# Tensor-engine filler matmuls in the slots of the second attention, with a bank argument added to `keep_busy`

A Trainium2 kernel in raw Bass, reviewed for correctness before it was run.

## The reference

~~~python
import numpy as np
import jax
import jax.numpy as jnp
def _softmax(x, axis=-1):
    return jax.nn.softmax(x, axis=axis)
def _gelu(x):
    return jax.nn.gelu(x, approximate=True)
def _silu(x):
    return jax.nn.silu(x)
def _sigmoid(x):
    return jax.nn.sigmoid(x)
def _layernorm(x, axis=-1, eps=1e-05):
    m = jnp.mean(x, axis=axis, keepdims=True)
    v = jnp.var(x, axis=axis, keepdims=True)
    return (x - m) / jnp.sqrt(v + eps)
def _scatter_add(tgt, idx, src, axis=0):
    return tgt.at[idx].add(src)
def _segment_sum(src, seg, n):
    return jax.ops.segment_sum(src, seg, n)
kernel_name = 'mk_hybrid_d1_jaxref_r8_488964'
def setup_inputs(seed: int=0):
    np.random.seed(seed)
    _w = jnp.asarray
    def _L0_attn_a_setup():
        import jax, jax.numpy as jnp
        import numpy as np
        EPS = 1e-05
        NUM_HEADS = 16
        def _linear_attention(x, Wq, Wk, Wv, Wo, bo):
            B, L, E = x.shape
            H = NUM_HEADS
            D = E // H
            q = (x @ Wq.T).reshape(B, L, H, D)
            k = (x @ Wk.T).reshape(B, L, H, D)
            v = (x @ Wv.T).reshape(B, L, H, D)
            phi_q = jax.nn.elu(q) + 1.0
            phi_k = jax.nn.elu(k) + 1.0
            pq = jnp.moveaxis(phi_q, 1, 0)
            pk = jnp.moveaxis(phi_k, 1, 0)
            vt = jnp.moveaxis(v, 1, 0)
            S0 = jnp.zeros((B, H, D, D), x.dtype)
            z0 = jnp.zeros((B, H, D), x.dtype)
            def step(carry, inp):
                S, z = carry
                pq_t, pk_t, v_t = inp
                S = S + pk_t[..., :, None] * v_t[..., None, :]
                z = z + pk_t
                num = jnp.einsum('bhd,bhde->bhe', pq_t, S)
                den = jnp.sum(pq_t * z, axis=-1, keepdims=True) + EPS
                return ((S, z), num / den)
            (_, _), out = jax.lax.scan(step, (S0, z0), (pq, pk, vt))
            out = jnp.moveaxis(out, 0, 1).reshape(B, L, E)
            return out @ Wo.T + bo
        key = jax.random.key(seed)
        ks = jax.random.split(key, 6)
        B, L, E = (4, 512, 128)
        s = 1.0 / np.sqrt(E)
        return {'x': jax.random.normal(ks[0], (B, L, E), jnp.float32), 'Wq': jax.random.normal(ks[1], (E, E), jnp.float32) * s, 'Wk': jax.random.normal(ks[2], (E, E), jnp.float32) * s, 'Wv': jax.random.normal(ks[3], (E, E), jnp.float32) * s, 'Wo': jax.random.normal(ks[4], (E, E), jnp.float32) * s, 'bo': jnp.zeros((E,), jnp.float32)}
    _L0_attn_a_in = _L0_attn_a_setup()
    def _L0_attn_b_setup():
        import jax, jax.numpy as jnp
        import numpy as np
        B, N, D_MODEL, H = (4, 256, 128, 16)
        key = jax.random.key(seed)
        k1, k2, k3 = jax.random.split(key, 3)
        x = jax.random.normal(k1, (B, N, D_MODEL), dtype=jnp.float32)
        Wqkv = jax.random.normal(k2, (3 * D_MODEL, D_MODEL), dtype=jnp.float32) * 0.02
        bqkv = jnp.zeros((3 * D_MODEL,), dtype=jnp.float32)
        Wo = jax.random.normal(k3, (D_MODEL, D_MODEL), dtype=jnp.float32) * 0.02
        bo = jnp.zeros((D_MODEL,), dtype=jnp.float32)
        return {'x': x, 'Wqkv': Wqkv, 'bqkv': bqkv, 'Wo': Wo, 'bo': bo}
    _L0_attn_b_in = _L0_attn_b_setup()
    def _L0_ffn_setup():
        import jax, jax.numpy as jnp
        import numpy as np
        B, S, D = (1, 256, 128)
        E, F = (16, 128)
        NG, TKG, K = (4, 2, 4)
        NSH = 2
        SCALE = 2.5
        STD = 0.02
        EPG = E // NG
        def _route(x_flat, router_w, bias):
            logits = x_flat.astype(jnp.float32) @ router_w.T
            scores = jax.nn.sigmoid(logits)
            s = scores + bias[None, :]
            sg = s.reshape(-1, NG, EPG)
            group_score = jax.lax.top_k(sg, 2)[0].sum(-1)
            gidx = jax.lax.top_k(group_score, TKG)[1]
            gmask = jnp.sum(jax.nn.one_hot(gidx, NG, dtype=jnp.float32), axis=1) > 0
            emask = jnp.repeat(gmask, EPG, axis=1)
            masked = jnp.where(emask, s, -1.0)
            topk_idx = jax.lax.top_k(masked, K)[1]
            tw = jnp.take_along_axis(scores, topk_idx, axis=1)
            tw = tw / (tw.sum(-1, keepdims=True) + 1e-20)
            tw = tw * SCALE
            return (topk_idx, tw)
        key = jax.random.key(seed)
        ks = jax.random.split(key, 8)
        return {'hidden_states': jax.random.normal(ks[0], (B, S, D), jnp.float32), 'router_w': jax.random.normal(ks[1], (E, D), jnp.float32) * STD, 'bias': jnp.zeros((E,), jnp.float32), 'gate_w': jax.random.normal(ks[2], (E, D, F), jnp.float32) * STD, 'up_w': jax.random.normal(ks[3], (E, D, F), jnp.float32) * STD, 'down_w': jax.random.normal(ks[4], (E, F, D), jnp.float32) * STD, 'sh_gate_w': jax.random.normal(ks[5], (D, NSH * F), jnp.float32) * STD, 'sh_up_w': jax.random.normal(ks[6], (D, NSH * F), jnp.float32) * STD, 'sh_down_w': jax.random.normal(ks[7], (NSH * F, D), jnp.float32) * STD}
    _L0_ffn_in = _L0_ffn_setup()
    _d = {'L0_attn_a_x': _L0_attn_a_in['x'], 'L0_attn_a_Wq': _L0_attn_a_in['Wq'], 'L0_attn_a_Wk': _L0_attn_a_in['Wk'], 'L0_attn_a_Wv': _L0_attn_a_in['Wv'], 'L0_attn_a_Wo': _L0_attn_a_in['Wo'], 'L0_attn_a_bo': _L0_attn_a_in['bo'], 'L0_attn_b_Wqkv': _L0_attn_b_in['Wqkv'], 'L0_attn_b_bqkv': _L0_attn_b_in['bqkv'], 'L0_attn_b_Wo': _L0_attn_b_in['Wo'], 'L0_attn_b_bo': _L0_attn_b_in['bo'], 'L0_ffn_router_w': _L0_ffn_in['router_w'], 'L0_ffn_bias': _L0_ffn_in['bias'], 'L0_ffn_gate_w': _L0_ffn_in['gate_w'], 'L0_ffn_up_w': _L0_ffn_in['up_w'], 'L0_ffn_down_w': _L0_ffn_in['down_w'], 'L0_ffn_sh_gate_w': _L0_ffn_in['sh_gate_w'], 'L0_ffn_sh_up_w': _L0_ffn_in['sh_up_w'], 'L0_ffn_sh_down_w': _L0_ffn_in['sh_down_w']}
    _x0 = _d['L0_attn_a_x']
    _d['L0_attn_a_x'] = jax.random.normal(jax.random.fold_in(jax.random.key(seed), 1), (8, 256, 128), dtype=_x0.dtype)
    del _x0
    return _d
def reference(L0_attn_a_x, L0_attn_a_Wq, L0_attn_a_Wk, L0_attn_a_Wv, L0_attn_a_Wo, L0_attn_a_bo, L0_attn_b_Wqkv, L0_attn_b_bqkv, L0_attn_b_Wo, L0_attn_b_bo, L0_ffn_router_w, L0_ffn_bias, L0_ffn_gate_w, L0_ffn_up_w, L0_ffn_down_w, L0_ffn_sh_gate_w, L0_ffn_sh_up_w, L0_ffn_sh_down_w):
    def _L0_attn_a_ref(x, Wq, Wk, Wv, Wo, bo):
        import jax, jax.numpy as jnp
        import numpy as np
        EPS = 1e-05
        NUM_HEADS = 16
        def _linear_attention(x, Wq, Wk, Wv, Wo, bo):
            B, L, E = x.shape
            H = NUM_HEADS
            D = E // H
            q = (x @ Wq.T).reshape(B, L, H, D)
            k = (x @ Wk.T).reshape(B, L, H, D)
            v = (x @ Wv.T).reshape(B, L, H, D)
            phi_q = jax.nn.elu(q) + 1.0
            phi_k = jax.nn.elu(k) + 1.0
            pq = jnp.moveaxis(phi_q, 1, 0)
            pk = jnp.moveaxis(phi_k, 1, 0)
            vt = jnp.moveaxis(v, 1, 0)
            S0 = jnp.zeros((B, H, D, D), x.dtype)
            z0 = jnp.zeros((B, H, D), x.dtype)
            def step(carry, inp):
                S, z = carry
                pq_t, pk_t, v_t = inp
                S = S + pk_t[..., :, None] * v_t[..., None, :]
                z = z + pk_t
                num = jnp.einsum('bhd,bhde->bhe', pq_t, S)
                den = jnp.sum(pq_t * z, axis=-1, keepdims=True) + EPS
                return ((S, z), num / den)
            (_, _), out = jax.lax.scan(step, (S0, z0), (pq, pk, vt))
            out = jnp.moveaxis(out, 0, 1).reshape(B, L, E)
            return out @ Wo.T + bo
        return _linear_attention(x, Wq, Wk, Wv, Wo, bo)
    def _L0_attn_b_ref(x, Wqkv, bqkv, Wo, bo):
        import jax, jax.numpy as jnp
        import numpy as np
        B, N, D_MODEL, H = (4, 256, 128, 16)
        b, n, _ = x.shape
        qkv = x @ Wqkv.T + bqkv
        qkv = qkv.reshape(b, n, H, -1).transpose(0, 2, 1, 3)
        q, k, v = jnp.split(qkv, 3, axis=-1)
        scale = k.shape[-1] ** 0.5
        scores = jnp.einsum('bhqd,bhkd->bhqk', q, k) / scale
        attn = jax.nn.softmax(scores, axis=-1)
        out = jnp.einsum('bhqk,bhkd->bhqd', attn, v)
        out = out.transpose(0, 2, 1, 3).reshape(b, n, -1)
        return out @ Wo.T + bo
    def _L0_ffn_ref(hidden_states, router_w, bias, gate_w, up_w, down_w, sh_gate_w, sh_up_w, sh_down_w):
        import jax, jax.numpy as jnp
        import numpy as np
        B, S, D = (1, 256, 128)
        E, F = (16, 128)
        NG, TKG, K = (4, 2, 4)
        NSH = 2
        SCALE = 2.5
        STD = 0.02
        EPG = E // NG
        def _route(x_flat, router_w, bias):
            logits = x_flat.astype(jnp.float32) @ router_w.T
            scores = jax.nn.sigmoid(logits)
            s = scores + bias[None, :]
            sg = s.reshape(-1, NG, EPG)
            group_score = jax.lax.top_k(sg, 2)[0].sum(-1)
            gidx = jax.lax.top_k(group_score, TKG)[1]
            gmask = jnp.sum(jax.nn.one_hot(gidx, NG, dtype=jnp.float32), axis=1) > 0
            emask = jnp.repeat(gmask, EPG, axis=1)
            masked = jnp.where(emask, s, -1.0)
            topk_idx = jax.lax.top_k(masked, K)[1]
            tw = jnp.take_along_axis(scores, topk_idx, axis=1)
            tw = tw / (tw.sum(-1, keepdims=True) + 1e-20)
            tw = tw * SCALE
            return (topk_idx, tw)
        x = hidden_states.reshape(-1, D)
        topk_idx, tw = _route(x, router_w, bias)
        combine = (jax.nn.one_hot(topk_idx, E, dtype=tw.dtype) * tw[..., None]).sum(1)
        h = jnp.einsum('td,edf->etf', x, gate_w)
        u = jnp.einsum('td,edf->etf', x, up_w)
        y = jnp.einsum('etf,efd->etd', jax.nn.silu(h) * u, down_w)
        routed = jnp.einsum('etd,te->td', y, combine)
        sh = jax.nn.silu(x @ sh_gate_w) * (x @ sh_up_w) @ sh_down_w
        return (routed + sh).reshape(hidden_states.shape)
    x = L0_attn_a_x
    x = x + _L0_attn_a_ref(_layernorm(x, axis=-1), L0_attn_a_Wq, L0_attn_a_Wk, L0_attn_a_Wv, L0_attn_a_Wo, L0_attn_a_bo)
    x = x + _L0_ffn_ref(_layernorm(x, axis=-1), L0_ffn_router_w, L0_ffn_bias, L0_ffn_gate_w, L0_ffn_up_w, L0_ffn_down_w, L0_ffn_sh_gate_w, L0_ffn_sh_up_w, L0_ffn_sh_down_w)
    x = x + _L0_attn_b_ref(_layernorm(x, axis=-1), L0_attn_b_Wqkv, L0_attn_b_bqkv, L0_attn_b_Wo, L0_attn_b_bo)
    x = x + _L0_ffn_ref(_layernorm(x, axis=-1), L0_ffn_router_w, L0_ffn_bias, L0_ffn_gate_w, L0_ffn_up_w, L0_ffn_down_w, L0_ffn_sh_gate_w, L0_ffn_sh_up_w, L0_ffn_sh_down_w)
    return x
_drawn_inputs = setup_inputs
def setup_inputs(seed=0):
    import zlib
    import numpy as np
    out = dict(_drawn_inputs(seed))
    spreads = {'L0_attn_a_bo': (0.0, 0.1),
     'L0_attn_b_bqkv': (0.0, 0.434),
     'L0_attn_b_bo': (0.0, 0.1),
     'L0_ffn_bias': (0.0, 0.558)}
    factors = {'L0_attn_b_Wqkv': 7.571,
     'L0_ffn_router_w': 6.006,
     'L0_ffn_gate_w': 4.028,
     'L0_ffn_up_w': 3.983,
     'L0_ffn_down_w': 4.014,
     'L0_ffn_sh_gate_w': 3.547,
     'L0_ffn_sh_up_w': 3.482,
     'L0_ffn_sh_down_w': 3.498}
    for name, (base, spread) in spreads.items():
        noise = np.random.default_rng([zlib.crc32(name.encode()), seed]).standard_normal(out[name].shape)
        drawn = base * np.exp(spread * noise) if base else spread * noise
        out[name] = jnp.asarray(drawn.astype(out[name].dtype))
    for name, factor in factors.items():
        out[name] = (out[name] * factor).astype(out[name].dtype)
    return out
~~~

## The kernel before

This version passed the check below.

Parts that the change does not touch are left out, as marked.

~~~python
import concourse.bass as bass
from concourse import mybir
from contextlib import ExitStack
CBUFS = 4
class NormSems:
    def __init__(self, sem, prefix, shifted):
        if shifted:
            self.nb = sem(prefix + "nb")
        self.st = sem(prefix + "st")
        self.mv = sem(prefix + "mv")
        self.ve = sem(prefix + "ve")
        self.rs = sem(prefix + "rs")
        self.xn = sem(prefix + "xn")
        self.xt = sem(prefix + "xt")
        self.xs = sem(prefix + "xs")
        self.xl = sem(prefix + "xl")
class AttentionSems:
    def __init__(self, sem, prefix, k, rows_read):
        self.lo = sem(prefix + "lo")
        self.qw = sem(prefix + "qw")
        self.qr = rows_read
        self.xv = sem(prefix + "xv")
# ... lines 23 to 72 left out
def hybrid_block(nc, ins, out):
    f32 = mybir.dt.float32
    f32r = mybir.dt.float32r
    ALU = mybir.AluOpType
    ACT = mybir.ActivationFunctionType
    AX = mybir.AxisListType
    (x_in, wq_a, wk_a, wv_a, wo_a, bo_a, wqkv_b, bqkv_b, wo_b, bo_b,
     router_w, router_bias, gate_w, up_w, down_w, sh_gate, sh_up, sh_down) = ins
    P = 128
    BATCH, SEQ, DM = x_in.shape
    TOKENS = BATCH * SEQ
    TILES = TOKENS // P
    CT = 4
    CHUNK = CT * P
    CHUNKS = TILES // CT
    H = 16
    HD = DM // H
    HG = 4
    BPC = CHUNK // SEQ
    SLOTS = HG * BPC
    EXPERTS = router_w.shape[0]
    SHARED = 2
    UNITS = EXPERTS + SHARED
    GROUPS, TOP_GROUPS, TOP_K = 4, 2, 4
    EPG = EXPERTS // GROUPS
    ROUTE_SCALE = 2.5
    LN_EPS = 1e-5
    DEN_EPS = 1e-5
    SOFTMAX_SCALE = float(HD) ** -0.5
    BIG = 3e38
    PIECES, UPP = 6, 3
# ... lines 104 to 106 left out
    with ctx:
        def sb(name, shape, dt=f32):
            return ctx.enter_context(nc.sbuf_tensor(name, shape, dt))
        def sem(name):
            return ctx.enter_context(nc.semaphore(name))
        X = sb("X", [P, TILES, DM])
        XH = sb("XH", [P, TOKENS], f32r)
        XL = sb("XL", [P, TOKENS], f32r)
        CB = sb("CB", [EXPERTS, TOKENS])
        PQ = sb("PQ", [P, CHUNK])
        CS = sb("CS", [P, CBUFS, CHUNK])
        WH = sb("WH", [P, UNITS, 3, P], f32r)
        WL = sb("WL", [P, UNITS, 3, P], f32r)
        stage = sb("stage", [P, 2, UPP, 3, P])
        QS = sb("QS", [P, HG, CHUNK], f32r)
        KS = sb("KS", [P, HG, CHUNK], f32r)
        Q2 = sb("Q2", [P, 2, SEQ], f32r)
        PT = sb("PT", [P, 2, 4, CHUNK])
        V = sb("V", [P, 2, CT, H, 32])
        PHI = sb("PHI", [P, 2, CHUNK])
        HP = sb("HP", [P, 2, CHUNK], f32r)
        OTS = sb("OTS", [P, CHUNK])
        OTOK = sb("OTOK", [P, CT, DM])
        OTT = sb("OTT", [P, CHUNK])
        XN = sb("XN", [P, CT, DM])
        XS = sb("XS", [P, CHUNK])
        XV = sb("XV", [P, CHUNK])
        MEXP = sb("MEXP", [P, 2, 2, P])
        MASK = sb("MASK", [P, P])
        nat = stage[:, 0, :, :, :].rearrange("p a b c -> p (a b) c")
        QKR = [OTT[:, 0:DM], XS[:, 0:DM]]
        QKH = sb("QKH", [P, 2, DM], f32r)
        QKL = sb("QKL", [P, 2, DM], f32r)
        WQH = sb("WQH", [P, 2, DM], f32r)
        WQL = sb("WQL", [P, 2, DM], f32r)
        WV = sb("WV", [P, 2, DM])
        WO = sb("WO", [P, 2, DM])
        RT = sb("RT", [P, EXPERTS])
        BO = sb("BO", [P, 2, DM])
        BV = sb("BV", [P, H, HD])
        RB = sb("RB", [P, EXPERTS])
        BROW = OTS[0:1, 0:3 * DM]
        SROW = CB[0:1, 0:2 * DM].rearrange("p (w x) -> p w x", w=2)
        BIAS = sb("BIAS", [P, 2])
        EIGHTH = sb("EIGHTH", [P, 1])
        HEADS = sb("HEADS", [P, HG])
        ident = sb("ident", [P, P])
        STT_ = sb("LNST", [P, CT, 6])
        MV = sb("MV", [P, CT, 2])
        VE = sb("VE", [P, CT])
        RS = sb("RS", [P, CT])
        RM = sb("RM", [P, CT])
        NB = sb("NB", [P, CT])
        NEG = sb("NEG", [P, CT])
# ... lines 161 to 164 left out
        NH = sb("NH", [P, CT])
        EPS = sb("EPS", [P, CT])
        ONE = sb("ONE", [P, 1])
# ... lines 168 to 170 left out
        SUMS = sb("SUMS", [P, 4])
        SUM_EPS = sb("SUM_EPS", [P, 1])
        RDEN = sb("RDEN", [P, CT, 4])
        TH64 = sb("TH64", [P, TILES, EXPERTS])
        SC = sb("SC", [P, CT, EXPERTS])
        SB8 = sb("SB8", [P, CT * GROUPS, 8])
        TOP = sb("TOP", [P, CT * GROUPS, 8])
        HALF = sb("HALF", [P, 1])
        RSCALE = sb("RSCALE", [P, CT])
        pool_junk = sb("pool_junk", [P, 1])
        T1 = sb("T1", [P, CT * GROUPS])
        GE = sb("GE", [P, CT, GROUPS + 8 - TOP_GROUPS])
        GM = sb("GM", [P, CT, 8])
        GR = sb("GR", [P, CT, GROUPS + 8 - TOP_GROUPS])
        GMK = sb("GMK", [P, CT, GROUPS])
        T4 = sb("T4", [P, CT, EXPERTS])
        ME = sb("ME", [P, CT, EXPERTS + 8 - TOP_K])
        EM = sb("EM", [P, CT, 8])
        ER = sb("ER", [P, CT, EXPERTS + 8 - TOP_K])
        W = sb("W", [P, CT, EXPERTS])
        SM = sb("SM", [P, CT])
        SME = sb("SME", [P, CT])
        RSM = sb("RSM", [P, CT])
        C = sb("C", [P, CT, EXPERTS])
        combine = nc.dram_tensor("combine_rows", [2, EXPERTS, TOKENS], f32).ap()
        spread = nc.dram_tensor("head_rows", [2, 2, H, 4, HD, CHUNK], f32).ap()
        READ_A = 2 * 16 * (CHUNKS - 1)
        TH = PT[:, 0, 0:2, :]
        AB = PT[:, 0, 2:4, :]
        GG = PT[:, 1, 0:3, :]
        KX = CS
        PK = HP[:, 0, :].bitcast(f32)
        GH = QS[:, 1:4, :]
        GL = KS[:, 1:4, :]
        S4 = ctx.enter_context(nc.psum_tensor("bank0123", [P, 4, 512], f32))
        BANK = [S4[:, i, :] for i in range(4)]
        BANK += [ctx.enter_context(nc.psum_tensor(f"bank{i}", [P, 512], f32)) for i in range(4, 8)]
        S = BANK[0:4]
        OT, PJ, MT, TP = BANK[4:8]
        G = [BANK[0], BANK[1], BANK[4]]
        U = [BANK[2], BANK[3], BANK[5]]
        BLOCKS = RDEN
        TP0 = [OT, TP, TP, TP]
        Y = BANK[6]
# ... lines 215 to 237 left out
        LN = [NormSems(sem, f"ln{k}_", k != 2) for k in range(4)]
        s_rows_read = [sem(f"head_rows{j}_loaded") for j in range(4)]
        AT = [AttentionSems(sem, f"at{k}_", k, s_rows_read) for k in range(2)]
        s_row_buffer = [sem(f"combine_row{i}_loaded") for i in range(CBUFS)]
        FF = [ExpertSems(sem, f"ff{k}_", s_row_buffer) for k in range(2)]
# ... lines 243 to 259 left out
        LAST_PAIR = 0
        ITEMS = SLOTS * CHUNKS
        PAIRS = ITEMS // 2
        LOADED = [0, 1, 2, 3, 5, 4]
        WEIGHT_ORDER = [UPP * p + i for p in LOADED for i in range(UPP)]
        PIECE_SLOTS = [9, 9, 10, 10, 11, 11, 14, 15, 16, 16, 17, 17, 24, 24, 25]
        PIECE_UNITS = {8: 15, 10: 16, 12: 17}
        POOL_ROUTE_SLOTS = [{23: (0,), 26: (2,), 28: (3,), 30: (5,), 32: (7,)},
                            {27: (0,), 28: (2,), 29: (3,), 31: (5,), 32: (7,)}]
        DVE_ROUTE_SLOTS = [{24: (1,), 25: (8,), 27: (2, 3), 29: (4, 5), 31: (6,)},
# ... lines 270 to 275 left out
        LINKS = 18
        WEIGHTS_SLOT = [34, 34]
        ROUTER_SLOT = [22, 26]
        def router_bank(k, c):
            return TP if k or c == CHUNKS - 1 else MT
        FIRST_SLOT = [0, 2]
        PROJECTION_SLOT = {2: 0, 4: 1}
        FEATURE_SLOT = {0: (0, 0)}
        for c, n in ((1, 4), (2, 11), (3, 19)):
            FEATURE_SLOT[n], FEATURE_SLOT[n + 1] = (0, c), (1, c)
        UNIT_SLOT = [36, 37]
        LATE_SLOTS = [{1: (36,), 2: (37,), 3: (38, 39), 4: (40,), 5: (41,), 6: (42,), 7: (43,), 9: (44,), 10: (45,),
# ... lines 288 to 290 left out
        LATE_UNITS = {2: (0, 1), 3: (2,), 4: (3, 4, 5), 5: (6, 7, 8, 9), 6: (10, 11, 12), 7: (13, 14), 10: (15, 16), 11: (17,)}
        POOL_ROUTE_AT = {False: {4: (0,), 7: (2,), 9: (3,), 11: (5,), 13: (7,)},
                         True: {0: (0,), 2: (2,), 4: (3,), 6: (5,), 8: (7,)}}
        DVE_ROUTE_AT = {False: {6: (1,), 7: (8,), 8: (2,), 9: (3,), 10: (4,), 11: (5,), 12: (6,)},
                        True: {1: (1, 8), 3: (2, 3), 5: (4, 5), 7: (6,)}}
        WEIGHTS_UNIT = {False: 14, True: 10}
        STATS_AT = {9: (0, 1), 10: (2, 3)}
        APPLY_AT = {13: (0, 1), 14: (2, 3)}
        def layers(eng, slot, unit):
            for k in range(2):
# ... lines 301 to 309 left out
                with eng.Fori(1, CHUNKS - 1) as c:
                    for u in range(UNITS):
                        unit(k, c, u, True, True, True)
                for u in range(UNITS):
                    unit(k, CHUNKS - 1, u, True, True, False)
            for u in range(12):
                unit(1, CHUNKS, u, False, True, False)
        block = ctx.enter_context(nc.Block())
        @block.sync
        def _(sp):
# ... lines 320 to 346 left out
            def first_rows(c):
                A = AT[0]
                for w in range(2):
                    sp.wait_ge(A.hi, 2 * (c - 1) + w + 1)
                    write_rows(A, c, w, False)
                    sp.wait_ge(A.lo, 2 * (c - 1) + w + 1)
                    write_rows(A, c, w, True)
                sp.wait_ge(A.qw, 16 * (4 + 6 * c))
                for j in range(HG):
# ... lines 356 to 361 left out
            def spread_rows(c):
                A = AT[1]
                for w in range(2):
                    sp.wait_ge(A.px, 2 * c + w + 1)
                    write_rows(A, c, w, False)
                    sp.wait_ge(A.lo, 2 * c + w + 1)
                    write_rows(A, c, w, True)
                sp.wait_ge(A.qw, 16 * 6 * (c + 1))
                for j in range(HG):
# ... lines 371 to 381 left out
            def rows(k, c):
                A, F = AT[k], FF[k]
# ... lines 384 to 415 left out
        def _(pool):
            pool.memset(ident[:, :], 0.0).then_inc(s_id, 1)
            pool.wait_ge(s_id, 1)
            pool.affine_select(out=ident[:, :], in_=ident[:, :], compare_op=ALU.not_equal, fill=1.0, base=0,
                               pattern=[[-1, P]], channel_multiplier=1).then_inc(s_id, 1)
            pool.memset(NH[:, :], -0.5)
# ... lines 422 to 537 left out
            def value_rows(k, c):
                A = AT[k]
# ... lines 540 to 571 left out
            def slot(k, n):
# ... lines 573 to 584 left out
                if k == 0:
# ... lines 586 to 600 left out
                    for q, at in enumerate(PIECE_SLOTS):
                        if at == n:
                            low_weight(q)
                    if n == 0 or g == 7 and c + 1 < CHUNKS:
                        value_rows(0, (n + 1) // SLOTS)
                    if n >= 5 and n - 1 in FEATURE_SLOT:
                        first_low(*FEATURE_SLOT[n - 1])
                else:
                    if g - 1 in PROJECTION_SLOT and c + 1 < CHUNKS:
                        rows_low(c + 1, PROJECTION_SLOT[g - 1])
                    if g == 3 and c + 1 < CHUNKS:
                        value_rows(1, c + 1)
# ... lines 613 to 626 left out
            def unit(k, c, u, cur, prev, more):
                F = FF[k]
                n = c * UNITS + u
                if cur if u >= 1 else prev:
                    pool.wait_ge(F.gh, n)
                    if u >= 4 or prev:
                        pool.wait_ge(F.d, n - 3)
                    pool.tensor_tensor(GL[:, (u - 1) % 3, :], GG[:, (u - 1) % 3, :],
                                       GH[:, (u - 1) % 3, :].bitcast(f32), ALU.subtract).then_inc(F.gl, 1)
                if k == 0 and cur and not prev and u in PIECE_UNITS:
                    low_weight(PIECE_UNITS[u])
                if prev and u == 12 and k == 0:
                    norm_pool(LN[2], c - 1)
                if k == 0 and prev and not cur and u in APPLY_AT:
                    pool.wait_ge(LN[2].rs, c)
                    pool.wait_ge(LN[2].xt, c - 1)
# ... lines 643 to 645 left out
                    i.then_inc(LN[2].xn, 1)
                if k == 0 and cur and prev and not more:
                    if u == 6:
                        value_rows(1, 0)
# ... lines 650 to 660 left out
        def _(act):
# ... lines 662 to 671 left out
            act.wait_ge(s_wt, 1)
            act.activation(WQH[:, :, :].rearrange("p a b -> p (a b)"), BANK[0][:, 0:2 * DM], ACT.Copy).then_inc(s_wqh, 1)
            def first_high_half(c):
                act.wait_ge(LN[0].xt, c + 1)
# ... lines 676 to 705 left out
            def halves(L, c):
                act.wait_ge(L.xt, c + 1)
                act.activation(ch(XH, c, CHUNK), TP[:, :], ACT.Copy)
                act.activation(XS[:, :], TP[:, :], ACT.Copy).then_inc(L.xs, 1)
            def biased_rows(c, w, bank):
                act.wait_ge(AT[1].pj, 2 * c + w + 1)
                if c:
                    act.wait_ge(AT[1].qw, 16 * 6 * c)
                act.activation(HP[:, w, :], bank[:, :], ACT.Identity, bias=BIAS[:, w:w + 1])
                act.activation(PHI[:, w, :], bank[:, :], ACT.Identity, bias=BIAS[:, w:w + 1]).then_inc(AT[1].px, 1)
            def high_weight(q):
                m = q // UPP
# ... lines 718 to 720 left out
            def slot(k, n):
                A, L, Lnext = AT[k], LN[2 * k], LN[2 * k + 1]
                c, g = n // SLOTS, n % SLOTS
                def features(w, c):
                    bank = MT if w else PJ
                    act.wait_ge(A.pj, 2 * c + w + 1)
                    if c:
                        act.wait_ge(A.ph, 2 * c + w - 1)
                    if c >= 2:
                        act.wait_ge(A.qw, 16 * (4 + 6 * (c - 1)))
                    act.activation(PHI[:, w, :], bank[:, :], ACT.Exp)
                    act.activation(bank[:, :], bank[:, :], ACT.Relu).then_inc(A.rl, 1)
                def full_blocks(x, i):
                    if x:
# ... lines 735 to 741 left out
                def probabilities(x, i):
                    if not 0 <= i < ITEMS:
                        return
                    if x == 1 and i == 0:
# ... lines 746 to 801 left out
                else:
                    if n == 3:
                        act.activation(scratch[:, :], NEG[:, 0:1], ACT.Exp)
                    probabilities(1, n - 4)
                    if g - 1 in PROJECTION_SLOT and c + 1 < CHUNKS:
                        biased_rows(c + 1, PROJECTION_SLOT[g - 1], PJ)
                    probabilities(0, n - 4)
                    output()
# ... lines 810 to 814 left out
                    for t in range(CT // 2):
                        i = act.activation(XN[:, t, :], X[:, (c - 2) * CT + t, :], ACT.Identity,
                                           bias=NB[:, t:t + 1], scale=RS[:, t:t + 1])
                    i.then_inc(Lnext.xn, 1)
                if n >= 20 and g == 4 and c - 2 < CHUNKS:
                    halves(Lnext, c - 2)
                if n >= ROUTER_SLOT[k] and g == ROUTER_SLOT[k] % SLOTS:
                    r = (n - ROUTER_SLOT[k]) // SLOTS
                    act.wait_ge(A.e4, r + 1)
                    act.activation(TH64[:, r * CT:(r + 1) * CT, :].rearrange("p a b -> p (a b)"),
                                   router_bank(k, r)[:, 0:CT * EXPERTS], ACT.Tanh, scale=0.5).then_inc(A.th, 1)
            def unit(k, c, u, cur, prev, more):
                F, A = FF[k], AT[k]
                n = c * UNITS + u
                if cur:
                    act.wait_ge(F.g, n + 1)
                    if u < SHARED and prev:
                        product_read(act, F, c - 1, u)
                    if u == 0 and not prev:
                        act.wait_ge(A.pv, ITEMS - 1)
                    act.activation(TH[:, u, :] if u < SHARED else G[u % 3][:, :], G[u % 3][:, :], ACT.Silu).then_inc(F.th, 1)
                if cur if u >= 1 else prev:
                    act.wait_ge(F.gg, n)
                    if u >= 4 or prev:
                        act.wait_ge(F.d, n - 3)
                    act.activation(GH[:, (u - 1) % 3, :], GG[:, (u - 1) % 3, :], ACT.Copy).then_inc(F.gh, 1)
                if k == 0 and cur and not prev and u in PIECE_UNITS:
                    high_weight(PIECE_UNITS[u])
                if prev and u == 2:
                    act.wait_ge(F.d, UNITS * c)
                    act.activation(OTT[:, :], Y[:, :], ACT.Copy).then_inc(F.yt, 1)
                if prev and u == 16 and k == 0:
                    halves(LN[2], c - 1)
                if k == 0 and cur and prev and not more and u in (7, 9):
                    biased_rows(0, u // 2 - 3, TP)
                if more and u == WEIGHTS_UNIT[prev] + 1:
                    act.wait_ge(A.e5, c + 2)
                    act.activation(ch(CB, c + 1, CHUNK), TP[0:EXPERTS, :], ACT.Copy).then_inc(A.cb, 1)
            layers(act, slot, unit)
        @block.tensor
        def _(pe):
            def three(out, wh, wl, vh, vl, start=True, stop=True):
                pe.matmul(out, wh, vh, start=start, stop=False)
                pe.matmul(out, wh, vl, start=False, stop=False)
                return pe.matmul(out, wl, vh, start=False, stop=stop)
            def keep_busy(times):
                for _ in range(times):
                    pe.matmul(BANK[1][:, 0:P], ident[:, :], ident[:, :], start=True, stop=True)
            pe.wait_ge(s_id, 2)
            keep_busy(12)
            pe.wait_ge(s_nat, 16 * 4)
            for m in range(4):
                i = pe.transpose(BANK[0][:, P * m:P * (m + 1)], nat[:, m, :], ident[:, :])
            i.then_inc(s_wt, 1)
            keep_busy(2)
            def turn(L, c):
                for t in range(CT):
                    i = pe.transpose(TP[:, P * t:P * (t + 1)], XN[:, t, :], ident[:, :])
                i.then_inc(L.xt, 1)
            def first_turn(c):
                pe.wait_ge(LN[0].xn, c + 1)
                for t in range(CT):
                    i = pe.transpose(TP0[c][:, P * t:P * (t + 1)], XN[:, t, :], ident[:, :])
                i.then_inc(LN[0].xt, 1)
            first_turn(0)
            keep_busy(1)
            pe.wait_ge(s_natb, 16 * 5)
            for m in range(4):
                pe.transpose(TP[:, P * m:P * (m + 1)], nat[:, 4 + m, :], ident[:, :])
            pe.transpose(BANK[3][:, 0:EXPERTS], nat[0:EXPERTS, 8, :], ident[0:EXPERTS, 0:EXPERTS]).then_inc(s_wt, 1)
            keep_busy(1)
            def bias_columns():
                pe.wait_ge(s_row2, 1)
                for w in range(2):
                    i = pe.matmul(TP[:, w:w + 1], SROW[:, w, :], ident[0:1, 0:1], start=True, stop=True)
                i.then_inc(s_col, 1)
            pe.wait_ge(s_wql, 1)
            def projection(c, w, bank):
                if w == 0:
                    pe.wait_ge(LN[2].xl, c + 1)
                if c == 0 and w == 0:
                    pe.wait_ge(s_qkl, 1)
                elif w == 0:
                    pe.wait_ge(AT[1].vd, c)
                else:
                    pe.wait_ge(AT[1].px, 2 * c + w)
                if c == 1 and w == 0:
                    pe.wait_ge(FF[0].gg, UNITS * CHUNKS)
                three(bank[:, :], QKH[:, w, :], QKL[:, w, :], ch(XH, c, CHUNK), ch(XL, c, CHUNK)).then_inc(AT[1].pj, 1)
            def values(k, c, bank):
                pe.wait_ge(AT[k].xv, c + 1)
                for t in range(CT):
                    m = pe.matmul(bank[:, P * t:P * (t + 1)], XV[:, P * t:P * (t + 1)], WV[:, k, :], start=True, stop=True)
                m.then_inc(AT[k].vm, 1)
            def slot(k, n):
                A, L, Lnext = AT[k], LN[2 * k], LN[2 * k + 1]
                c, g = n // SLOTS, n % SLOTS
                def features(w, cc):
# ... lines 913 to 915 left out
                    if cc and w == 1:
                        pe.wait_ge(A.ph, 2 * cc)
                    three((MT if w else PJ)[:, :], WQH[:, w, :], WQL[:, w, :], ch(XH, cc, CHUNK), ch(XL, cc, CHUNK))\
                        .then_inc(A.pj, 1)
                def products(i):
# ... lines 921 to 931 left out
                    for h in range(4):
# ... lines 933 to 935 left out
                        if i and h == 2:
                            pe.wait_ge(A.mk, 2 * i)
                        pe.matmul(S[h][:, 0:SEQ], keys[r, j, k0:k0 + P], queries[r, q0:q0 + SEQ], start=True, stop=True)
                        pe.matmul(S[h][:, SEQ:SEQ + P], keys[r, j, k0 + P:k0 + SEQ], queries[r, q0 + P:q0 + SEQ],
                                  start=True, stop=True).then_inc(A.s1, 1)
                def scores(x, i):
                    if not 0 <= i < ITEMS:
                        return
                    cc, j, b = item(i)
# ... lines 945 to 952 left out
                    for h in (2 * x, 2 * x + 1):
                        r = slice(32 * h, 32 * h + 3 * HD)
                        for t in range(2):
                            o = SEQ * b + P * t
                            m = pe.matmul(S[h][:, SEQ * t:SEQ * (t + 1)], QS[r, j, o:o + P], KS[r, j, SEQ * b:SEQ * (b + 1)],
                                          start=True, stop=True)
                        m.then_inc(A.s1[x], 1)
                def maxima(i):
                    if not 0 <= i < ITEMS:
                        return
                    for x in range(2):
# ... lines 964 to 968 left out
                    for t in range(2):
                        m = pe.transpose(MT[:, P * t:P * (t + 1)], MEXP[:, i % 2, t, :], ident[:, :])
                    m.then_inc(A.mt, 1)
                def scores_less_maxima(x, i):
                    if not 0 <= i < ITEMS:
                        return
                    cc, j, b = item(i)
# ... lines 976 to 980 left out
                    for h in (2 * x, 2 * x + 1):
                        r = slice(32 * h, 32 * h + 3 * HD + 1)
                        for t in range(2):
                            o = SEQ * b + P * t
                            m = pe.matmul(S[h][:, SEQ * t:SEQ * (t + 1)], KS[r, j, o:o + P], Q2[r, i % 2, :],
                                          start=True, stop=True)
                        m.then_inc(A.s2[x], 1)
                def values_product(i):
                    if not 0 <= i < ITEMS:
                        return
                    cc, j, b = item(i)
# ... lines 992 to 1001 left out
                    for kt in range(2):
                        q0 = kt * P if k == 0 else 0
                        for h in range(4):
                            src = PT[:, i % 2, h, SEQ * kt:SEQ * (kt + 1) - q0]
                            m = pe.matmul(OT[32 * h:32 * (h + 1), SEQ * b + q0:SEQ * (b + 1)],
                                          V[:, cc % 2, 2 * b + kt, HG * h + j if k == 0 and cc == 0 else HG * j + h, :], src,
                                          start=(kt == 0), stop=(kt == 1), skip_group_check=True)
                    m.then_inc(A.pv, 1)
                def output_turn():
                    q = (n - 7) // 2
                    if n % 2 == 0 or not 0 <= q < PAIRS:
                        return
                    pe.wait_ge(A.ot, q + 1)
# ... lines 1015 to 1032 left out
                    for t in range(CT):
                        m = pe.transpose(TP[:, P * t:P * (t + 1)], OTS[:, P * t:P * (t + 1)], ident[:, :])
                    m.then_inc(A.nt, 1)
                def router(bank):
                    for t in range(CT):
                        m = pe.matmul(bank[:, EXPERTS * t:EXPERTS * (t + 1)], XS[:, P * t:P * (t + 1)], RT[:, :],
                                      start=True, stop=True)
                    m.then_inc(A.e4, 1)
                def side_steps():
# ... lines 1042 to 1050 left out
                    if n >= 14 and g == 6 and c - 1 < CHUNKS:
                        pe.wait_ge(A.nm, HG * c)
                        for t in range(CT):
                            m = pe.transpose(TP[:, P * t:P * (t + 1)], OTOK[:, t, :], ident[:, :])
                        m.then_inc(A.e1, 1)
                    if n >= 16 and g == 0 and c - 2 < CHUNKS:
# ... lines 1057 to 1059 left out
                        for t in range(CT):
                            m = pe.matmul(TP[:, P * t:P * (t + 1)], OTT[:, P * t:P * (t + 1)], WO[:, k, :],
                                          start=True, stop=True)
                        m.then_inc(A.e2, 1)
                    if n >= 20 and g == 4 and c - 2 < CHUNKS:
# ... lines 1065 to 1069 left out
                        else:
                            pe.wait_ge(A.th, CHUNKS - 1)
                        turn(Lnext, c - 2)
                    if k == 0 and n >= 22 and g == 6:
                        pe.wait_ge(Lnext.xs, c - 1)
                        if c == 2:
                            pe.wait_ge(A.ph, 2 * CHUNKS)
                        router(router_bank(k, (n - ROUTER_SLOT[k]) // SLOTS))
                    if k == 1 and n >= 26 and g == 2:
                        pe.wait_ge(Lnext.xs, c - 2)
                        if c <= CHUNKS:
                            pe.wait_ge(A.nm, HG * (c - 1) + 2)
                        elif c == CHUNKS + 1:
                            pe.wait_ge(A.res, CHUNKS)
                        router(router_bank(k, (n - ROUTER_SLOT[k]) // SLOTS))
                if k == 0:
                    if n == 0:
                        features(0, 0)
                        features(1, 0)
                    if 0 <= n - 3 < ITEMS:
                        products(n - 3)
                    output_turn()
                    side_steps()
                    if g == 2 and n < ITEMS:
                        pe.wait_ge(A.ph, 2 * c + 1)
                        values(0, c, PJ)
                        if c == 0:
                            keep_busy(6)
                    values_product(n - 4)
                    if n and n in FEATURE_SLOT:
                        features(*FEATURE_SLOT[n])
                else:
                    scores(0, n - 2)
                    scores_less_maxima(1, n - 4)
                    maxima(n - 3)
                    output_turn()
                    side_steps()
                    if g in PROJECTION_SLOT and c + 1 < CHUNKS:
                        projection(c + 1, PROJECTION_SLOT[g], PJ)
                    elif g == 6 and c + 1 < CHUNKS:
                        pe.wait_ge(A.px, 2 * c + 4)
                        values(1, c + 1, PJ)
                    scores(1, n - 2)
                    scores_less_maxima(0, n - 4)
                    values_product(n - 5)
                if n == WEIGHTS_SLOT[k]:
                    if k == 0:
                        pe.wait_ge(A.vd, CHUNKS)
                    else:
                        pe.wait_ge(A.vd, CHUNKS)
                    routing_weights(A, 0, PJ)
            def routing_weights(A, c, bank):
                pe.wait_ge(A.ct, c + 1)
                for t in range(CT):
                    i = pe.transpose(bank[0:EXPERTS, P * t:P * (t + 1)], C[:, t, :], ident[:, :])
                i.then_inc(A.e5, 1)
            def unit(k, c, u, cur, prev, more):
                F, A, L = FF[k], AT[k], LN[2 * k + 1]
                n = c * UNITS + u
                if cur:
                    if u == 0:
                        pe.wait_ge(L.xl, c + 1)
                    if u == 0 and not prev:
                        if k == 0:
                            pe.wait_ge(A.mk, 2 * ITEMS)
                            pe.wait_ge(A.fb, 2 * ITEMS)
                            pe.wait_ge(s_wl, len(PIECE_SLOTS))
                        else:
                            pe.wait_ge(A.ex[0], ITEMS)
                            pe.wait_ge(A.ex[1], ITEMS)
                    if u == 2 and not prev:
                        pe.wait_ge(A.ot, PAIRS)
                        pe.wait_ge(A.cb, 1)
                        if k == 0:
                            pe.wait_ge(A.ph, 2 * CHUNKS)
                        else:
                            pe.wait_ge(A.vd, CHUNKS)
                    vh, vl = ch(XH, c, CHUNK), ch(XL, c, CHUNK)
                    w = weights_of(u)
                    if k == 0 and not prev and w in WEIGHT_ORDER[len(PIECE_SLOTS):]:
                        pe.wait_ge(s_wl, WEIGHT_ORDER.index(w) + 1)
                    if u >= 3 or prev:
                        pe.wait_ge(F.gg, n - 2)
                    three(G[u % 3][:, :], WH[:, w, 0, :], WL[:, w, 0, :], vh, vl).then_inc(F.g, 1)
                    if u >= 3 or prev:
                        product_read(pe, F, c, u - 3)
                    three(U[u % 3][:, :], WH[:, w, 1, :], WL[:, w, 1, :], vh, vl).then_inc(F.u, 1)
                if cur if u >= 3 else prev:
                    du = (u - 3) % UNITS
                    w = weights_of(du)
                    pe.wait_ge(F.gl, n - 2)
                    if du == 0 and prev:
                        pe.wait_ge(F.yt, c)
                    if du == 0 and not prev and k == 1:
                        pe.wait_ge(A.q2, ITEMS)
                    if du == 0 and not prev and k == 0:
                        pe.wait_ge(A.th, CHUNKS - 1)
                    three(Y[:, :], WH[:, w, 2, :], WL[:, w, 2, :], GH[:, du % 3, :], GL[:, du % 3, :],
                          start=(du == 0), stop=(du == UNITS - 1)).then_inc(F.d, 1)
                if prev and u == 4:
                    pe.wait_ge(F.yt, c)
                    for t in range(CT):
                        i = pe.transpose(TP[:, P * t:P * (t + 1)], OTT[:, P * t:P * (t + 1)], ident[:, :])
                    i.then_inc(F.e1, 1)
                if prev and u == 15 and k == 0:
                    pe.wait_ge(LN[2].xn, 2 * c)
                    if more:
                        pe.wait_ge(A.cb, c + 2)
                    if cur and not more:
                        pe.wait_ge(AT[1].vd, 1)
                    if not cur:
                        pe.wait_ge(AT[1].nm, 2)
                    turn(LN[2], c - 1)
                if k == 0 and cur and prev and not more:
                    if u == 6:
                        pe.wait_ge(F.res, c)
# ... lines 1186 to 1198 left out
        def _(dve):
# ... lines 1200 to 1252 left out
            dve.wait_ge(s_id, 2)
            dve.tensor_reduce(EIGHTH[:, :], ident[:, 0:P:HD], AX.X, ALU.add).then_inc(s_cd, 1)
            dve.tensor_reduce(SUM_EPS[:, :], SUMS[:, :], AX.X, ALU.add).then_inc(s_cd, 1)
            first_apply()
            dve.wait_ge(s_wqh, 1)
            dve.tensor_tensor(WQL[:, :, :].rearrange("p a b -> p (a b)"), BANK[0][:, 0:2 * DM],
                              WQH[:, :, :].rearrange("p a b -> p (a b)").bitcast(f32), ALU.subtract).then_inc(s_wql, 1)
            first_low_half(0)
            dve.tensor_copy(WV[:, 0, :], BANK[0][:, 2 * DM:3 * DM])
            dve.tensor_copy(WO[:, 0, :], BANK[0][:, 3 * DM:4 * DM])
            dve.wait_ge(s_wt, 2)
            dve.tensor_copy(RT[:, :], BANK[3][:, 0:EXPERTS]).then_inc(s_w0, 1)
            first_stats(1)
            def route(A, c, part):
# ... lines 1267 to 1305 left out
                if part == 6:
# ... lines 1307 to 1311 left out
                    link(17, dve.reciprocal(RSM[:, :], SME[:, :]))
            def values(c, bank):
                dve.wait_ge(AT[1].vm, c + 1)
                if c >= 2:
                    dve.wait_ge(AT[1].pv, SLOTS * (c - 1))
                dve.tensor_tensor(V[:, c % 2, :, :, 0:HD], bank[:, :].rearrange("p (t h c) -> p t h c", t=CT, h=H),
                                  BV[:, :, :].unsqueeze(1).broadcast_to([P, CT, H, HD]), ALU.add).then_inc(AT[1].vd, 1)
            def slot(k, n):
# ... lines 1320 to 1334 left out
                def features(w, c):
                    dve.wait_ge(A.rl, 2 * c + w + 1)
                    dve.scalar_tensor_tensor(out=PHI[:, w, :] if c else PK if w else PQ[:, :], in0=PHI[:, w, :], scalar=1.0,
                                             in1=(MT if w else PJ)[:, :], op0=ALU.min, op1=ALU.add).then_inc(A.ph, 1)
                def maxima(x, i):
                    if not 0 <= i < ITEMS:
                        return
                    dve.wait_ge(A.s1[x], 2 * i + 2)
# ... lines 1343 to 1347 left out
                def queries_with_maxima(i):
                    if not 0 <= i < ITEMS:
                        return
                    cc, j, b = item(i)
                    dve.wait_ge(A.mt, i + 1)
                    if i >= 2:
                        dve.wait_ge(A.s2[0], 2 * i - 2)
                    dve.tensor_tensor(Q2[:, i % 2, :], MT[:, 0:SEQ], QS[:, j, SEQ * b:SEQ * (b + 1)].bitcast(f32),
                                      ALU.add).then_inc(A.q2, 1)
                def normalised():
                    q = (n - 7) // 2
                    if n % 2 == 0 or not 0 <= q < PAIRS:
                        return
                    cc, j = q // HG, q % HG
# ... lines 1362 to 1415 left out
            def unit(k, c, u, cur, prev, more):
                F = FF[k]
                n = c * UNITS + u
                if cur:
# ... lines 1420 to 1428 left out
                    else:
# ... lines 1430 to 1434 left out
                        dve.wait_ge(F.b, c * EXPERTS + e + 1)
                        if u >= 3 or prev:
                            dve.wait_ge(F.gl, n - 2)
                        dve.tensor_tensor(gg, ab, G[u % 3][:, :], ALU.mult).then_inc(F.gg, 1)
# ... lines 1439 to 1444 left out
                if k == 0 and prev and u == 11:
                    norm_aggregate(LN[2], c - 1, 2)
                if k == 0 and cur and prev and not more and u == 11:
                    values(0, TP)
                if k == 0 and prev and cur and u in APPLY_AT:
# ... lines 1450 to 1454 left out
_INS = ['L0_attn_a_x', 'L0_attn_a_Wq', 'L0_attn_a_Wk', 'L0_attn_a_Wv', 'L0_attn_a_Wo', 'L0_attn_a_bo', 'L0_attn_b_Wqkv',
        'L0_attn_b_bqkv', 'L0_attn_b_Wo', 'L0_attn_b_bo', 'L0_ffn_router_w', 'L0_ffn_bias', 'L0_ffn_gate_w', 'L0_ffn_up_w',
        'L0_ffn_down_w', 'L0_ffn_sh_gate_w', 'L0_ffn_sh_up_w', 'L0_ffn_sh_down_w']
_OUTS = [((8, 256, 128), 'float32')]
def kernel(**inputs):
# ... lines 1460 to 1465 left out
    for name in _INS:
        a = _np.ascontiguousarray(inputs[name])
        arrays[f"in_{name}_dram"] = a
        args.append(nc.dram_tensor(f"in_{name}_dram", a.shape, _mybir.dt.from_np(a.dtype), kind="ExternalInput").ap())
    shape, dtype = _OUTS[0]
    out = nc.dram_tensor("out_0_dram", shape, _mybir.dt.from_np(_np.dtype(dtype)), kind="ExternalOutput").ap()
# ... lines 1472 to 1475 left out
~~~

## The change

The tensor engine's clock drops when it idles, and the softmax-attention slots leave it waiting on the vector and scalar engines. The change lets `keep_busy` take a destination and issues two identity matmuls at the end of each second-attention slot from slot 5 on that carries no projection or value matmul. The results are not meant to be read. They go to columns 256 to 383 of `MT`, because the maxima transposes and their reader use only columns 0 to 255.

~~~diff
--- before.py
+++ after.py
@@ -856,11 +856,11 @@
             def three(out, wh, wl, vh, vl, start=True, stop=True):
                 pe.matmul(out, wh, vh, start=start, stop=False)
                 pe.matmul(out, wh, vl, start=False, stop=False)
                 return pe.matmul(out, wl, vh, start=False, stop=stop)
-            def keep_busy(times):
+            def keep_busy(times, bank=BANK[1][:, 0:P]):
                 for _ in range(times):
-                    pe.matmul(BANK[1][:, 0:P], ident[:, :], ident[:, :], start=True, stop=True)
+                    pe.matmul(bank, ident[:, :], ident[:, :], start=True, stop=True)
             pe.wait_ge(s_id, 2)
             keep_busy(12)
             pe.wait_ge(s_nat, 16 * 4)
             for m in range(4):
@@ -1111,8 +1111,10 @@
                         values(1, c + 1, PJ)
                     scores(1, n - 2)
                     scores_less_maxima(0, n - 4)
                     values_product(n - 5)
+                    if n >= 5 and not (c + 1 < CHUNKS and (g in PROJECTION_SLOT or g == 6)):
+                        keep_busy(2, MT[:, 2 * P:3 * P])
                 if n == WEIGHTS_SLOT[k]:
                     if k == 0:
                         pe.wait_ge(A.vd, CHUNKS)
                     else:
~~~

## The check

The check is the build for the chip, then a run in the instruction-level simulator with its race detector on. The run must end, and the outputs must be finite and agree with the reference within bounds. The ways it can end:

A. it passes
B. a data race: two accesses to the same memory (SBUF, PSUM or DRAM) that nothing orders, a PSUM bank conflict among them
C. a semaphore race: a wait that different increments can meet, or an increment or clear that is not ordered with a wait and can change what the wait sees
D. deadlock or hang: instructions wait on each other for ever, whether the build finds the cycle, the simulator stops, or the run times out
E. NaN or inf turns up in an output or on the way
F. wrong values: finite, but they differ from the reference by more than the check allows
G. a read of memory that was never written or still holds another tile's data, or an access out of bounds
H. the build refuses the kernel: no space, an operand or instruction that the hardware rules do not allow, or a check of the builder such as low-precision accumulation
I. the chip stops the program with an error

## The review, before the run

Sizes: `P` = 128, `SEQ` = 256, `CHUNKS` = 4, `SLOTS` = 8, `ITEMS` = 32. The new matmuls carry no wait and no increment. Everything therefore depends on what already orders the PE against other users of `MT`, which is `BANK[6]`, the same bank as `Y`.

**1. `MT` against the vector engine's maxima read (least trust).**
- In slot n the PE runs `maxima(n - 3)`, which transposes into `MT[:, 0:256]` and raises `A.mt` to n-2.
- That releases `queries_with_maxima(n - 3)` on DVE, which reads `MT[:, 0:SEQ]` and raises `A.q2` to n-2.
- Later in the same slot the PE writes `MT[:, 2 * P:3 * P]`. The columns are disjoint, but the bank and all four quadrants are the same.
- The PSUM page of the Trainium skill says a TensorE write and a VectorE read of one bank and quadrant collide even at disjoint columns, so the ordering must be by bank.

What the PE knows at that point, taking n = 5 (c = 0, g = 5, so the guard lets it through):
- `maxima(2)` has been issued, and DVE is released to read for item 2.
- `scores_less_maxima(0, 1)` needs `Q2` of item 1, so `A.q2` >= 2 is known. Item 2's read would need `A.q2` >= 3.
- The first PE consumer of that value is `scores_less_maxima(1, n - 4)` in slot 6.
- `scores(1, 3)` depends on `S[2:4]` being free, and `values_product(0)` on probabilities of item 0. Neither needs item 2's queries.
- `scores_less_maxima(0, 1)` overwrites `S[0:2]`, so it must follow DVE's `maxima(0, 3)`. That covers the `MT` read only if DVE issues `queries_with_maxima(2)` before `maxima(0, 3)`. The DVE slot body is not shown. PE order produces `scores(0, n - 2)` first and the transposes third, so the opposite order is the natural one.

So the PE write and the DVE read of one bank look unordered. The same pattern recurs in every admitted slot up to n = 34, the last with a maxima item (i = 31). The old `keep_busy` avoided this by using `BANK[1]` when nothing read it.

**2. `MT` as `Y` in the late slots.**
- The guard has a lower bound, `n >= 5`, but no upper one. Once c >= 3, `c + 1 < CHUNKS` is false, so every slot issues the fillers.
- Layer 1's slots reach at least 50 (`ROUTER_SLOT[1]` + 24), while its units start at `UNIT_SLOT[1]` = 37.
- `Y` accumulation opens at u = 3 (`start=(du == 0)`) and closes at du = 17.
- A late slot after unit 3 would put identity values in `Y[:, 256:384]`. Its `start=True` would also clear the written bits of the whole bank, so the next `Y` matmul would overwrite earlier experts' sums.
- `pe.wait_ge(A.q2, ITEMS)` protects the maxima from `Y`, but not `Y` from the fillers.
- It comes long after slot 5.

**3. Checked and found safe.**
- Layer 0's last `Y`: `maxima(0)` already reuses the bank at slot 3, so n >= 5 adds no earlier use.
- The next maxima transposes follow the fillers on the same engine and use columns 0 to 255 with their own start.
- Router bank: `router_bank(1, c)` is always `TP`, so there is no clash there.
- Operands: `ident` is complete after `pe.wait_ge(s_id, 2)` and is only read afterwards.
- Shape: 128 output columns fp32, inside one bank and in bounds. The default argument keeps the old calls unchanged.
- Semaphores: none added, so counts and waits are unchanged and no new cycle exists.
- Numerics: identity times identity is finite, and before the late slots of point 2 the filler result itself has no reader.

The likeliest first report is the bank conflict between the fillers and `queries_with_maxima`. If the hidden DVE order closes it, the `Y` corruption is the next fault.

Chances: A 4%, B 69%, C 1%, D 1%, E 1%, F 18%, G 2%, H 2%, I 2%.
Forecast: B.

## The result

The version failed with a data race.

~~~text
PsumBankConflict: PSUM bank conflict (core 0): PE WRITE(bank6) and the earlier DVE READ(bank6) both use PSUM bank 6, partitions 0-31, and nothing orders them: the earlier instruction is DVE instruction #556 and engine PE is only synchronized with DVE instructions through #555. Two engines may not access one 2048-byte PSUM bank within the same 32-partition quadrant at the same time, reads included and whether or not their bytes overlap (here partitions 0-127 on DVE and 0-127 on PE): the bank is one single-ported RAM per partition and the hardware does not arbitrate. On trn2 the NEFF runs to completion and NRT reports TRAINIUM_NC_ERROR_TYPE_PSUM_COLLISION (NRT_EXEC_COMPLETED_WITH_ERR, code 1004), a colliding read can return corrupted data and a colliding Activation or DVE write is mostly dropped; measured for every pairing of a PE write, an Activation read or write and a DVE read or write in one block, clean across quadrants and across banks. Order the two with a semaphore wait, or put them on different banks. (neuron-cc's scheduler fences such pairs, in a pass concourse does not run; Tile serializes the accesses to each PSUM bank.)
Prior Instruction I-8172 : DVE TensorTensor wait:S[at1_s2a]>=2 out=[dt.float32r@Q2_set:[[512, 128], [1, 256]]] in=[dt.float32@bank6_set:[[512, 128], [1, 256]], dt.float32@QS_set+512:[[2048, 128], [1, 256]]] op=AluOpType.add  update:S[at1_q2]++1
Current Instruction I-4830 :  PE Matmult out=[dt.float32@bank6_set+256:[[512, 128], [1, 128]]] in=[dt.float32@ident_set:[[128, 128], [1, 128]], dt.float32@ident_set:[[128, 128], [1, 128]]] start_tensor_calc=True stop_tensor_calc=True tile_size=(128, 128) tile_position=(0, 0) 
~~~

## The repair

A later version passed the same check. Against the failing version:

~~~diff
--- before.py
+++ after.py
@@ -1106,20 +1106,23 @@
                     side_steps()
                     if g in PROJECTION_SLOT and c + 1 < CHUNKS:
                         projection(c + 1, PROJECTION_SLOT[g], PJ)
                     elif g == 6 and c + 1 < CHUNKS:
                         pe.wait_ge(A.px, 2 * c + 4)
                         values(1, c + 1, PJ)
                     scores(1, n - 2)
                     scores_less_maxima(0, n - 4)
                     values_product(n - 5)
-                    if n >= 5 and not (c + 1 < CHUNKS and (g in PROJECTION_SLOT or g == 6)):
-                        keep_busy(2, MT[:, 2 * P:3 * P])
+                    if 5 <= n < UNIT_SLOT[k] and n % 2:
+                        keep_busy(2, OT[:, SEQ:SEQ + P])
+                    elif 5 < n < WEIGHTS_SLOT[k] and (g == 0 or c + 1 >= CHUNKS):
+                        pe.wait_ge(A.vd, min(c + 1, CHUNKS))
+                        keep_busy(2, PJ[:, 0:P])
                 if n == WEIGHTS_SLOT[k]:
                     if k == 0:
                         pe.wait_ge(A.vd, CHUNKS)
                     else:
                         pe.wait_ge(A.vd, CHUNKS)
                     routing_weights(A, 0, PJ)
             def routing_weights(A, c, bank):
                 pe.wait_ge(A.ct, c + 1)
                 for t in range(CT):
~~~

## Why

**The fault.** The added lines are `if n >= 5 and not (c + 1 < CHUNKS and (g in PROJECTION_SLOT or g == 6)):` and `keep_busy(2, MT[:, 2 * P:3 * P])`. They write columns 256 to 383 of `MT`, bank 6. DVE reads columns 0 to 255 of that bank in `queries_with_maxima`. The columns are disjoint, but the bank and quadrants are the same, and the fillers carry no wait.

**Reading the message.**
- The prior instruction waits `S[at1_s2a]>=2`. It matches `dve.wait_ge(A.s2[0], 2 * i - 2)`, so 2i - 2 = 2 and i = 2.
- The output `Q2_set` at offset 0 fits `Q2[:, i % 2, :]`. The input offset `QS_set+512` gives j = 1, b = 0.
- The current instruction reads `ident_set` twice and writes `bank6_set+256` with 128 columns. That is a filler.

**Order of events.**
1. In slot 5 the PE runs `maxima(n - 3)`, which is `maxima(2)`. Its transposes into `MT[:, 0:256]` raise `A.mt`.
2. That releases DVE's read for item 2.
3. Later in slot 5 the PE runs `scores(1, 3)`, `scores_less_maxima(0, 1)` and `values_product(0)`, then the fillers. None of these consumes item 2's `Q2`.
4. The first PE consumer of that `Q2` is `scores_less_maxima(1, 2)` in slot 6.

The tool agrees: the read is DVE instruction #556, and the PE is synchronized only through #555. Slot 5 is an inference. Slot 6 is excluded by `g == 6`, and by slot 7 the PE must have passed the consumer in slot 6.

**What the repair does.** Removing `MT` as the target removes this race. On the printed lines the new targets have their last reader ordered before the filler, except in slot 5, where `values_product(0)` has just written `OT` and its own waits are not printed:
- **`OT[:, SEQ:SEQ + P]` on odd slots.** In an odd slot from 7 on, `output_turn` has already waited `pe.wait_ge(A.ot, q + 1)` with q = (n - 7)//2, which covers every earlier pair. That `A.ot` frees this bank is supported by `pe.wait_ge(A.ot, PAIRS)` before unit 2, whose `G[2]` is `BANK[4]`. An odd slot has just written an even item, in columns 0 to 255. The next slot's product overwrites 256 to 511 with `start=(kt == 0)`.
- **`PJ[:, 0:P]` on some even slots.** `pe.wait_ge(A.vd, min(c + 1, CHUNKS))` waits for DVE's `values` read of the last value product put into `PJ`, written at g = 6 of an earlier chunk (slot 6 for n = 8, slot 14 for n = 16, slot 22 for n = 24 and later). For c = 1 and 2 `projection` uses the same wait value before it next writes `PJ`; from c = 3 on there is no further projection.

The repair therefore orders the accesses and does not merely silence the check.

The limits `n < UNIT_SLOT[k]` and `n < WEIGHTS_SLOT[k]` keep fillers off `OT` and `PJ` once units or `routing_weights` use those banks. They do not cure the reported race. The `bank` argument of `keep_busy` is unrelated and stays.

**A second fault, never reached.** The failing guard had no upper limit, and `Y` is also `BANK[6]`. If slots still run between units once `Y` is open, as `LATE_SLOTS` and `LATE_UNITS` suggest (the body of `layers` is not printed in full), they would put identity values into an open `Y` accumulation. Leaving `MT` removes this too. No run shows it.

**Not settled.** The evidence does not show which DVE instruction #555 is, which of the two fillers was flagged, or whether later slots would also be reported.

## On a chip

Yes, if the two accesses overlap in time. The PSUM page of the Trainium skill reports that a TensorE write meeting a VectorE read in one bank and quadrant raises `PSUM_COLLISION` (status 1004) even at disjoint columns, and that the colliding reader mostly gets wrong data. Here that data would be the row maxima that go into `Q2`.

## The review in hindsight

The forecast was right and named the exact pair: a filler in slot 5 against `queries_with_maxima(2)`. The deciding step was to judge by bank instead of by column, then list what the PE already knows at that point: "`A.q2` >= 2 is known. Item 2's read would need `A.q2` >= 3."

The review also found a path that could have ordered the pair, through `scores_less_maxima(0, 1)` and DVE's `maxima(0, 3)`. It left that path open because the DVE slot body was not printed, and judged the unsafe order the natural one. The tool's "only synchronized with DVE instructions through #555" shows that no PE wait before the filler covers the read.

The point about late slots and `Y` was sound reasoning from `Y = BANK[6]` and the missing upper limit. The run stopped before it could be tested, and the repair no longer touches that bank.

## What to carry to other kernels

When filler or warm-up matmuls are added, treat the whole PSUM bank as the target, since unused columns of a bank that another engine reads are not free space. Find the accesses to that bank by other engines, writes as well as reads, on both sides of the filler. For each earlier one, name the wait by which the PE has already passed it at the filler's place in code order; for each later one, name what makes that engine wait until the filler is done. A PE wait that comes only in the next slot does not order the filler behind an earlier read. Check every alias of the bank over the full range of the guard, upper end included.
